# A change to a kernel

A Trainium2 kernel in raw Bass. Each change is traced through the code before it is run; then its result is given, and at the end why.

## The inputs

From the reference program:

~~~python
kernel_name = 'mk_metaformer_d2_conv_nhwc256_r4_c0e1d2'
~~~

The reference program's inputs, by name, type and shape:

~~~text
x: float32 [32, 16, 16, 64]
L0_conv_w1: float32 [3, 3, 64, 64]
L0_conv_b1: float32 [64]
L0_conv_w2: float32 [3, 3, 64, 64]
L0_conv_b2: float32 [64]
L0_ffn_router_w: float32 [8, 64]
L0_ffn_w1: float32 [8, 64, 64]
L0_ffn_b1: float32 [8, 64]
L0_ffn_w2: float32 [8, 64, 64]
L0_ffn_b2: float32 [8, 64]
L1_conv_Wd: float32 [8, 64, 64]
L1_conv_Wc: float32 [64, 512]
L1_conv_bc: float32 [64]
L1_ffn_Wr: float32 [64, 8]
L1_ffn_br: float32 [8]
L1_ffn_W1: float32 [8, 64, 64]
L1_ffn_b1: float32 [8, 64]
L1_ffn_g1: float32 [8, 64]
L1_ffn_be1: float32 [8, 64]
L1_ffn_m1: float32 [8, 64]
L1_ffn_v1: float32 [8, 64]
L1_ffn_W2: float32 [8, 64, 64]
L1_ffn_b2: float32 [8, 64]
L1_ffn_g2: float32 [8, 64]
L1_ffn_be2: float32 [8, 64]
L1_ffn_m2: float32 [8, 64]
L1_ffn_v2: float32 [8, 64]
L1_ffn_Wo: float32 [8, 64, 64]
L1_ffn_bo: float32 [8, 64]
~~~

## The kernel

This version passes the check below. Parts that the changes do not touch are left out, as marked.

~~~python
from contextlib import ExitStack
import concourse.bass as bass
from concourse import mybir
ALU = mybir.AluOpType
ACT = mybir.ActivationFunctionType
AX = mybir.AxisListType
F32 = mybir.dt.float32
F32R = mybir.dt.float32r
P = 128
B, H, W, C = 32, 16, 16, 64
E = 8
T = 4
# ... lines 13 to 38 left out
def rep(ap, axis, n):
    shape = list(ap.shape)
    shape[axis] = n
    return ap.broadcast_to(shape)
def metaformer_kernel(nc, a, out):
    ctx = ExitStack()
    with ctx:
# ... lines 46 to 52 left out
        bank = [pair[i // 2][:, i % 2, :] for i in range(8)]
# ... lines 54 to 61 left out
        ident = sb("ident", [P, P])
# ... lines 63 to 157 left out
        S = sem
# ... lines 159 to 161 left out
        consts, consts_v, zeroed = S("consts"), S("consts_v"), S("zeroed")
# ... lines 163 to 167 left out
        conv_wT, conv_wTs, conv_v, conv_vs = S("conv_wT"), S("conv_wTs"), S("conv_v"), S("conv_vs")
# ... lines 169 to 173 left out
        tok_var_over = S("tok_var_over")
        tok_twice_std = S("tok_twice_std")
        tok_rstd_ready = S("tok_rstd_ready")
        tok_bias_ready = S("tok_bias_ready")
        tok_share_1 = S("tok_share_1")
        tok_share = S("tok_share")
        tok_normed_scalar = S("tok_normed_scalar")
        tok_centred_pool = S("tok_centred_pool")
        tok_normed_pool = S("tok_normed_pool")
        rows_T = S("rows_T")
        rows_T_copied = S("rows_T_copied")
        trace_done = S("trace_done")
        trace_ready = S("trace_ready")
        rtrace_ready = S("rtrace_ready")
        trace_scaled = S("trace_scaled")
        root_trace = S("root_trace")
        gram_done = S("gram_done")
        A_ready = S("A_ready")
        ones_set = S("ones_set")
        ns_square = [S(f"ns_square{g}") for g in range(NG)]
        ns_q = [S(f"ns_q{g}") for g in range(NG)]
        ns_cube = [S(f"ns_cube{g}") for g in range(NG)]
        ns_p = [S(f"ns_p{g}") for g in range(NG)]
        third_vec = S("third_vec")
        third_applied = S("third_applied")
        fourth_vec = S("fourth_vec")
        y_terms = S("y_terms")
        y_ready = S("y_ready")
        conv1_done = S("conv1_done")
        conv1_relu = S("conv1_relu")
        conv2_done = S("conv2_done")
        conv2_tanh = S("conv2_tanh")
        gate_rows_ready = S("gate_rows_ready")
        gate_in_psum = S("gate_in_psum")
        gate_ready = S("gate_ready")
        first_x1 = S("first_x1")
        gated = S("gated")
        x1_ready = S("x1_ready")
        moe_slot_stats = S("moe_slot_stats")
        moe_mean_var = S("moe_mean_var")
        moe_var_eps = S("moe_var_eps")
        moe_rstd_ready = S("moe_rstd_ready")
        moe_centred = S("moe_centred")
        moe_normed = S("moe_normed")
        moe_residual = S("moe_residual")
        tok_T = S("tok_T")
        tok_T_copied = S("tok_T_copied")
        logits_done = S("logits_done")
        route_step = S("route_step")
        route_tanh = S("route_tanh")
        c_T = S("c_T")
        c_copied = S("c_copied")
        c_written = [S(f"c_written{h}") for h in range(2)]
        c_spread = [S(f"c_spread{k}") for k in range(KP)]
        hidden_done = S("hidden_done")
        hidden_gelu = S("hidden_gelu")
        hidden_scaled = S("hidden_scaled")
        second_done = S("second_done")
        moe_y_copied = S("moe_y_copied")
        moe_y_back = S("moe_y_back")
        moe_added = S("moe_added")
        ln_summed = [S(f"ln_summed{st}") for st in range(2)]
        ln_centred = [S(f"ln_centred{st}") for st in range(2)]
        ln_squared = [S(f"ln_squared{st}") for st in range(2)]
        ln_var_ready = [S(f"ln_var_ready{st}") for st in range(2)]
        ln_rstd_ready = [S(f"ln_rstd_ready{st}") for st in range(2)]
        ln_normed = [S(f"ln_normed{st}") for st in range(2)]
        ln_last_normed, ln_eps = S("ln_last_normed"), S("ln_eps")
        mix_T = S("mix_T")
        mix_padded = S("mix_padded")
        conv_done = S("conv_done")
        conv_copied = S("conv_copied")
        mix_back_done = S("mix_back_done")
        mix_added = S("mix_added")
        ffn_T = S("ffn_T")
        ffn_T_copied = S("ffn_T_copied")
        batch_sum = S("batch_sum")
        rt_tensor = S("rt_tensor")
        rt_logits = S("rt_logits")
        rt_vector = S("rt_vector")
# ... lines 254 to 259 stand in the diff
        const_added = S("const_added")
        layer1_done = S("layer1_done")
        layer1_relu = S("layer1_relu")
        layer2_done = S("layer2_done")
        layer2_scaled = S("layer2_scaled")
        layer3_done = S("layer3_done")
        ffn_y_copied = S("ffn_y_copied")
        ffn_y_back = S("ffn_y_back")
        ffn_added = S("ffn_added")
        stored = S("stored")
        x_dram = a["x"].rearrange("b h w c -> (b h w c)").rearrange("(i p n) -> p i n", p=P, n=T * C)
        o_dram = out.rearrange("b h w c -> (b h w c)").rearrange("(i p n) -> p i n", p=P, n=T * C)
        def blk(t, b):
            return t[:, bass.ds(2 * b, 2), :].rearrange("p i (t c) -> p (i t) c", c=C)
        COL_TRACE, COL_THIRD, COL_FOURTH, COL_C1, COL_C2, COL_INV, COL_OVER = 272, 288, 292, 296, 300, 320, 336
        SCALAR_SLOTS = 6
        THIRD = [2.25 ** k / 3.0 for k in range(ROUNDS + 2)]
        ROUTE = 16
        def halves(j):
            return slice(C * j, C * (j + 1))
        def group(g):
            return slice(GP * g, GP * (g + 1))
        def state(g, n):
            return bank[g][:, 0:GP * (C + 1)].rearrange("p (i c) -> p i c", c=C + 1)[:, :, 0:n]
        inv_std, var_over = ([bank[gr][:, at:at + 16] for gr in range(NG)] for at in (COL_INV, COL_OVER))
        block = ctx.enter_context(nc.Block())
        @block.sync
        def _(sp):
            for half in range(2):
                first = slice(GP // 2 * half, GP // 2 * (half + 1))
                sp.dma_start(x[:, first, :], x_dram[:, first, :]).then_inc(x_first[half], 16)
            for g in range(1, NG):
                sp.dma_start(x[:, GP * g:GP * (g + 1), :], x_dram[:, GP * g:GP * (g + 1), :]).then_inc(x_in[g], 16)
            sp.wait_ge(zeroed, 2)
            for name in VECS:
                sp.dma_start(vec_rows[ROW[name]:ROW[name] + KP, :],
                             a[name].rearrange("(k two) h -> k (two h)", two=2)).then_inc(w_vec, 16)
            for half in range(2):
                s = slice(C * half, C * (half + 1))
                sp.dma_start(vec_rows[ROW_GB1:ROW_GB1 + 1, s], a["L0_conv_b1"].rearrange("(a c) -> a c", a=1)).then_inc(w_vec, 16)
                sp.dma_start(vec_rows[ROW_GB2:ROW_GB2 + 1, s], a["L0_conv_b2"].rearrange("(a c) -> a c", a=1)).then_inc(w_vec, 16)
                sp.dma_start(vec_rows[ROW_ROUTER:ROW_B1, s], a["L0_ffn_router_w"]).then_inc(w_vec, 16)
                sp.dma_start(vec_rows[ROW_B1:NROWS, s], a["L0_ffn_b1"]).then_inc(w_vec, 16)
                sp.dma_start(vec_rows[ROW_BC:ROW_BC + 1, s], a["L1_conv_bc"].rearrange("(a c) -> a c", a=1)).then_inc(w_vec, 16)
            for half in range(2):
                s = slice(C * half, C * (half + 1))
                sp.dma_start(wd[s, :, :], a["L1_conv_Wd"].rearrange("(k two) c e -> two c k e", two=2)[half]).then_inc(w_conv, 16)
            sp.dma_start(wc[:, :, :], a["L1_conv_Wc"].rearrange("o (d e) -> o d e", d=8)).then_inc(w_conv, 16)
            for half in range(2):
                s = slice(C * half, C * (half + 1))
                sp.dma_start(gw1[s, :], a["L0_conv_w1"][1, 1]).then_inc(w_gate, 16)
                sp.dma_start(gw2[s, :], a["L0_conv_w2"][1, 1]).then_inc(w_gate, 16)
            for half in range(2):
                s = slice(C * half, C * (half + 1))
                sp.dma_start(f2[s, :, :], a["L1_ffn_W2"].rearrange("(k two) h o -> two h k o", two=2)[half]).then_inc(w_f2, 16)
            for half in range(2):
                s = slice(C * half, C * (half + 1))
                sp.dma_start(w1f[s, :].rearrange("p (e h) -> p e h", e=E), a["L0_ffn_w1"].rearrange("e c h -> c e h")).then_inc(w_moe, 16)
                sp.dma_start(w2[s, :, :], a["L0_ffn_w2"].rearrange("e h c -> h e c")).then_inc(w_moe, 16)
            for th in range(2):
                for it in range(T):
                    first = C * th + it
                    sp.dma_start(b2m[first:first + T * (E - 1) + 1:T, it, :], a["L0_ffn_b2"]).then_inc(w_moe, 16)
            for half in range(2):
                s = slice(C * half, C * (half + 1))
                sp.dma_start(f1f[s, :].rearrange("p (e h) -> p e h", e=E), a["L1_ffn_W1"].rearrange("e c h -> c e h")).then_inc(w_ffn, 16)
                sp.dma_start(fo[s, :, :], a["L1_ffn_Wo"].rearrange("(k two) h c -> two h k c", two=2)[half]).then_inc(w_ffn, 16)
                sp.dma_start(fo2[s, :, :], a["L1_ffn_Wo"].rearrange("e h c -> h e c")).then_inc(w_ffn, 16)
            for part in range(2):
                sp.dma_start(bo[E * part:E * (part + 1), :], a["L1_ffn_bo"]).then_inc(w_ffn, 16)
            sp.dma_start(wr[:, :], a["L1_ffn_Wr"]).then_inc(w_ffn, 16)
            sp.dma_start(br[:, :], rep(a["L1_ffn_br"].rearrange("(a e) -> a e", a=1), 0, P)).then_inc(w_ffn, 16)
            for b in range(NB):
                sp.wait_ge(c_written[b % 2], 32 * (b // 2 + 1))
                for k in range(KP):
                    wait(sp, hidden_scaled, KP * (b - 2) + k + 1)
                    wait(sp, c_spread[k], 32 * b)
                    for th in range(2):
                        sp.dma_start(spread[b % 2][halves(th), 2 * k:2 * k + 2, :, :].rearrange("p e i n -> p (e i n)"),
                                     rep(c_dram.ap()[b, th, 2 * k:2 * k + 2].rearrange("(a e) n -> a (e n)", a=1), 0, C)).then_inc(c_spread[k], 16)
# ... lines 340 to 358 left out
        def _(pool):
            g = nc.gpsimd
            g.memset(neg_half[:, :], -0.5).then_inc(consts, 1)
            g.memset(pos_half[:, :], 0.5).then_inc(consts, 1)
            g.memset(vec_rows[:, :], 0.0).then_inc(zeroed, 1)
            g.memset(b2m[:, :, :], 0.0).then_inc(zeroed, 1)
            g.memset(ident[:, :], 0.0).then_inc(consts, 1)
            g.memset(half_ident[:, :], 0.0).then_inc(consts, 1)
            g.memset(half_mean[:, :], 0.0).then_inc(consts, 1)
            g.memset(sel_f[:, :, :], 0.0).then_inc(consts, 1)
            g.memset(same_img[:, :], 0.0).then_inc(consts, 1)
            for e in range(E):
                g.memset(rank[:, :].rearrange("p (h e r) -> p h e r", h=2, e=E)[:, :, e, :], float(E - e)).then_inc(consts, 1)
            pool.wait_ge(consts, 15)
            g.memset(same_img[0:C, 0:C], 1.0).then_inc(consts, 1)
            pool.wait_ge(consts, 16)
            g.memset(same_img[C:P, C:P], 1.0).then_inc(consts, 1)
            pool.wait_ge(consts, 17)
# ... lines 377 to 379 left out
            fill(ident[:, :], 1.0, 0, [[-1, P]]).then_inc(consts, 1)
            n = 18
            for tile, value, step in ((half_ident, 0.5, (0, -C)), (half_mean, 1.0 / B, (0, -C, C))):
                for base in step:
                    pool.wait_ge(consts, n)
                    fill(tile[:, :], value, base, [[-1, tile.shape[1]]]).then_inc(consts, 1)
                    n += 1
            for base in (0, -E):
                pool.wait_ge(consts, n)
                fill(sel_f[:, :, :].rearrange("p k (u h) -> p k u h", u=2), 1.0, base, [[-2, KP], [-1, 2], [0, C]]).then_inc(consts, 1)
# ... lines 390 to 394 left out
            def tok_over(col):
                return rep(col.rearrange("p (n o) -> p n o", o=1), 2, C)
# ... lines 397 to 449 left out
            def moe_x1(b):
# ... lines 451 to 454 left out
                gb = rep(gate[:, 2 * b:2 * b + 2, :].rearrange("p i (o c) -> p i o c", o=1), 2, T)
# ... lines 456 to 467 left out
            def moe_sub(b):
# ... lines 469 to 472 left out
                g.tensor_tensor(xc[:, :, :], blk(x, b), rep(mv[:, 0:T2, 0].rearrange("p (n o) -> p n o", o=1), 2, C),
                                ALU.subtract).then_inc(moe_centred, 1)
            def moe_mult(b):
# ... lines 476 to 481 left out
                g.tensor_tensor(xnb[:, b % 2].rearrange("p (t i) c -> p t i c", i=2), xc[:, :, :].rearrange("p (i t) c -> p t i c", i=2),
                                rep(rstd[:, 0:T2].rearrange("p (i t o) -> p t i o", i=2, o=1), 3, C), ALU.mult).then_inc(moe_normed, 1)
# ... lines 484 to 517 left out
            def ffn_normed(b):
# ... lines 519 to 521 left out
                rs_ = rep(ln_rstd[:, 1, b % 2, :].rearrange("p (i t o) -> p t i o", i=2, o=1), 3, C)
# ... lines 523 to 542 left out
            ct = rep(ctab[:, :].rearrange("p (o n) -> p o n", o=1), 1, 2)
# ... lines 544 to 546 left out
        def _(dve):
            v = nc.vector
            def over(col, n, c=C):
                return rep(col.rearrange("p (n o) -> p n o", o=1), 2, c)
# ... lines 551 to 645 left out
            def moe_mult(b):
# ... lines 647 to 651 left out
                v.tensor_tensor(xnb[:, u].rearrange("p (t i) c -> p t i c", i=2), xc[:, :, :].rearrange("p (i t) c -> p t i c", i=2),
                                rep(rstd[:, 0:T2].rearrange("p (i t o) -> p t i o", i=2, o=1), 3, C), ALU.mult).then_inc(moe_normed, 1)
            def route(b, n):
# ... lines 655 to 657 left out
                bc = lambda col: rep(col.rearrange("p (h r o) -> p h r o", h=2, o=1), 3, E)
# ... lines 659 to 733 left out
            def ln_mult(st, b):
# ... lines 735 to 739 left out
                rs_ = rep(ln_rstd[:, st, b % 2, :].rearrange("p (i t o) -> p t i o", i=2, o=1), 3, C)
# ... lines 741 to 765 left out
            def x1_gated(b):
                dve.wait_ge(gate_ready, 1)
                gx = blk(xn, 0).rearrange("p (i t) c -> p i t c", t=T)
                gb = rep(gate[:, 0:2, :].rearrange("p i (o c) -> p i o c", o=1), 2, T)
# ... lines 770 to 1018 left out
            brb = rep(br[:, :].rearrange("p (o e) -> p o e", o=1), 1, T)
# ... lines 1020 to 1037 left out
            def ffn_scale(n):
# ... lines 1039 to 1045 left out
                for u in range(2):
                    h = pair_of("layer2", n)[:, u, :].rearrange("p (j n) -> p j n", j=2)
                    w = rep(wspread[:, k, u].rearrange("p (o t) n -> p o (t n)", o=1), 1, 2)
# ... lines 1049 to 1067 left out
        def _(act_e):
# ... lines 1069 to 1102 left out
            def wd_copy():
                act_e.wait_ge(conv_wT, 1)
                for half in range(2):
                    s.activation(wdT[:, :, half, :], bank[4][0:C, :].rearrange("p (d c) -> p d c", d=8), ACT.Copy).then_inc(conv_wTs, 1)
            def wc_copy():
                act_e.wait_ge(conv_wT, 2)
                s.activation(wcT[:, :, :].rearrange("p d c -> p (d c)"), bank[5][0:C, :], ACT.Copy).then_inc(conv_wTs, 1)
# ... lines 1110 to 1112 left out
            def sel_copy():
                act_e.wait_ge(consts, 25)
# ... lines 1115 to 1306 left out
        def _(pe):
# ... lines 1308 to 1311 left out
            def rows_out(gr, c):
# ... lines 1313 to 1315 left out
                for i in range(GP):
                    last = t.transpose(bank[4 + c][:, P * i:P * (i + 1)], xn[:, GP * gr + i, P * c:P * (c + 1)], ident[:, :])
                last.then_inc(rows_T, 1)
            def gram(gr):
                pe.wait_ge(rows_T_copied, 2 * gr + 2)
                pe.wait_ge(trace_ready, gr + 1)
                for i in range(GP):
                    for c in range(2):
                        for j in range(2):
                            img = xT[:, gr % 2, c, P * i + C * j:P * i + C * (j + 1)]
                            last = t.matmul(state(gr, C)[halves(j), i, :], img, img, start=(c == 0), stop=(c == 1))
                last.then_inc(gram_done, 1)
            def square(gr, k):
                if k:
                    pe.wait_ge(ns_p[gr], k)
                else:
                    pe.wait_ge(A_ready, gr + 1)
                n = C if k == 2 else C + 1
                for i in range(GP):
                    for j in range(2):
                        last = t.matmul(state(gr, n)[halves(j), i, :], Pm[halves(j), GP * gr + i, 0:C], Pm[halves(j), GP * gr + i, 0:n],
                                        start=True, stop=True)
                last.then_inc(ns_square[gr], 1)
            def cube(gr, k):
                pe.wait_ge(ns_q[gr], k + 2)
                n = C if k % 2 else C + 1
                for i in range(GP):
                    for j in range(2):
                        last = t.matmul(state(gr, n)[halves(j), i, :], Pm[halves(j), GP * gr + i, 0:C], Qm[halves(j), GP * gr + i, 0:n],
                                        start=True, stop=True)
                last.then_inc(ns_cube[gr], 1)
            def third(gr):
                pe.wait_ge(ns_q[gr], ROUNDS + 2)
                for i in range(GP):
                    for j in range(2):
                        last = t.matmul(bank[gr][halves(j), COL_THIRD + i:COL_THIRD + i + 1], Pm[halves(j), GP * gr + i, 0:C],
                                        Qm[halves(j), GP * gr + i, C:C + 1], start=True, stop=True)
                last.then_inc(third_vec, 1)
            def fourth(gr):
                pe.wait_ge(third_applied, gr + 1)
                for i in range(GP):
                    for j in range(2):
                        last = t.matmul(bank[gr][halves(j), COL_FOURTH + i:COL_FOURTH + i + 1], Qm[halves(j), GP * gr + i, 0:C],
                                        cvec[halves(j), GP * gr + i:GP * gr + i + 1], start=True, stop=True)
                last.then_inc(fourth_vec, 1)
            def gate_conv1(gr):
                pe.wait_ge(y_ready, gr + 1)
                pe.wait_ge(w_gate, W_GATE)
                for j in range(2):
                    last = t.matmul(bank[gr][halves(j), COL_C1:COL_C1 + GP], gw1[halves(j), :], yv[halves(j), group(gr)], start=True, stop=True)
                last.then_inc(conv1_done, 1)
            def gate_conv2(gr):
                pe.wait_ge(conv1_relu, gr + 1)
                for j in range(2):
                    last = t.matmul(bank[gr][halves(j), COL_C2:COL_C2 + GP], gw2[halves(j), :], g1[halves(j), group(gr)], start=True, stop=True)
                last.then_inc(conv2_done, 1)
            def gate_spread(gr):
                pe.wait_ge(gate_rows_ready, gr + 1)
                t.matmul(bank[gr][:, 0:GP * C], same_img[:, :], gspread[:, group(gr), :].rearrange("p i c -> p (i c)"),
                         start=True, stop=True).then_inc(gate_in_psum, 1)
            def vecs_out():
                pe.wait_ge(w_vec, W_VEC)
                t.transpose(bank[7][:, 0:NROWS], vec_rows[:, :], ident[0:NROWS, 0:NROWS]).then_inc(vecs_ready, 1)
            def wd_out():
                pe.wait_ge(w_conv, W_CONV)
                pe.wait_ge(rows_T_copied, 2 * NG - 1)
                for k in range(4):
                    last = t.transpose(bank[4][0:C, P * k:P * (k + 1)], wd[:, k, :], ident[:, :])
                last.then_inc(conv_wT, 1)
            def wc_out():
                pe.wait_ge(rows_T_copied, 2 * NG)
                for d in range(8):
                    last = t.transpose(bank[5][0:C, C * d:C * (d + 1)], wc[:, d, :], ident[0:C, 0:C])
                last.then_inc(conv_wT, 1)
            def conv_product():
                pe.wait_ge(conv_wTs, 3)
                for d in range(8):
                    last = t.matmul(bank[4][:, C * d:C * (d + 1)], wdT[:, d, :, :].rearrange("p o c -> p (o c)"),
                                    wcT[:, d, :], start=True, stop=True)
                last.then_inc(conv_v, 1)
            def scale2_out():
                pe.wait_ge(bn_step, 10)
                pe.wait_ge(c_copied, NB)
                for k in range(KP):
# ... lines 1400 to 1405 stand in the diff
                for j in range(T):
                    last = t.transpose(bank[6][:, P * j:P * (j + 1)], xnb[:, b % 2, 2 * j:2 * j + 2, :].rearrange("p i c -> p (i c)"), ident[:, :])
                last.then_inc(tok_T, 1)
            def moe_logits(b):
                pe.wait_ge(tok_T_copied, b + 1)
                wait(pe, c_copied, b)
                if b == 0:
                    pe.wait_ge(router_ready, 2)
                o = bank[7][:, 0:T2 * E].rearrange("p (h e i u) -> p h u i e", h=2, e=E, i=2)
                for j in range(T):
                    last = t.matmul(o[:, j // 2, j % 2], xs[:, b % 3, P * j:P * (j + 1)], router[:, :, :], start=True, stop=True)
                last.then_inc(logits_done, 1)
            def moe_c(b):
                pe.wait_ge(route_step, ROUTE * (b + 1))
                t.transpose(bank[7][:, P:2 * P], cw[:, :, :].rearrange("p h q -> p (h q)"), ident[:, :]).then_inc(c_T, 1)
            def moe_first(b, k):
                N = KP * b + k
                wait(pe, hidden_scaled, N - 1)
                if N == 0:
                    pe.wait_ge(w_moe, W_MOE)
                if N < 2:
                    pe.wait_ge(gate_ready, 2 * N + 2)
                if k == 0:
                    pe.wait_ge(tok_T_copied, b + 1)
                for u in range(2):
                    e = 2 * k + u
                    for i in range(2):
                        for th in range(2):
                            last = t.matmul(pair[N % 2][halves(th), i, 2 * P * u:2 * P * (u + 1)], w1f[halves(i), C * e:C * (e + 1)],
                                            xs[halves(i), b % 3, 2 * P * th:2 * P * (th + 1)], start=True, stop=True)
                last.then_inc(hidden_done, 1)
            def moe_bias(b):
                wait(pe, moe_y_copied, b)
                if b == 0:
                    pe.wait_ge(conv_vs, 1)
                    pe.wait_ge(conv_wTs, 3)
                pe.wait_ge(c_copied, b + 1)
                for u in range(2):
                    for th in range(2):
                        for i in range(2):
                            t.matmul(pair[2][halves(i), th, P * u:P * (u + 1)], b2m[halves(th), 2 * i + u, :], cT[halves(th), b % 2, :],
                                     start=(u == 0), stop=False)
            def moe_second(b, k):
                N = KP * b + k
                if k == 0:
                    moe_bias(b)
                pe.wait_ge(hidden_scaled, N + 1)
                for u in range(2):
                    for th in range(2):
                        for i in range(2):
                            last = t.matmul(pair[2][halves(i), th, 0:2 * P], w2[halves(th), 2 * k + u, :], scaled[halves(th), N % 3, u, i, :],
                                            start=False, stop=(k == KP - 1 and u == 1))
                last.then_inc(second_done, 1)
            def moe_back(b):
                pe.wait_ge(moe_y_copied, b + 1)
                wait(pe, tok_T_copied, min(b + 4, NB))
                if b == NB - 1:
                    pe.wait_ge(f2_scaled, 2)
                o = bank[7 if b == NB - 1 else 6].rearrange("p (i t c) -> p t i c", i=2, t=T)
                for j in range(T):
                    last = t.transpose(o[:, j], yTs[:, P * j:P * (j + 1)], ident[:, :])
                last.then_inc(moe_y_back, 1)
            def mix_x(b):
                pe.wait_ge(ln_normed[0], b + 1)
                wait(pe, mix_padded, b)
                if b == 0:
                    pe.wait_ge(moe_added, NB - 1)
                for j in range(T):
                    last = t.transpose(bank[6][:, P * j:P * (j + 1)], ln_x[:, 0, b % 2, 2 * j:2 * j + 2, :].rearrange("p i c -> p (i c)"), ident[:, :])
                last.then_inc(mix_T, 1)
            def ffn_x(b):
                if b < NB - 2:
                    pe.wait_ge(ln_normed[1], b + 1)
                else:
                    pe.wait_ge(ln_last_normed, b - NB + 3)
                wait(pe, ffn_T_copied, b - 1)
                if b == 1:
                    pe.wait_ge(rt_vector, R_U16)
                o = bank[2 + b % 2].rearrange("p (j t n) -> p t j n", j=2, t=T)
                for j in range(T):
                    last = t.transpose(o[:, j], ln_x[:, 1, b % 2, 2 * j:2 * j + 2, :].rearrange("p i c -> p (i c)"), ident[:, :])
                last.then_inc(ffn_T, 1)
            def mix_conv(b):
                pe.wait_ge(mix_padded, b + 1)
                wait(pe, conv_copied, b - 1)
                if b == 1:
                    pe.wait_ge(moe_added, NB)
                rows = [xp[halves(i), b % 2].rearrange("p r j w -> p (r j) w") for i in range(2)]
                for d, (dx, dy) in enumerate(DIRECTIONS):
                    for i in range(2):
                        src = rows[i][:, 2 * (1 - dy):2 * (1 - dy + H), 1 - dx:1 - dx + W].rearrange("p a (q h u) -> p h a q u", h=2, u=2)
                        for half in range(2):
                            last = t.matmul(pair[2 * (b % 2)][halves(half), i, 0:2 * P], vconv[halves(i), d, :], src[:, half],
                                            start=(d == 0), stop=(d == 7))
                last.then_inc(conv_done, 1)
            def mix_back(b):
                pe.wait_ge(conv_copied, b + 1)
                wait(pe, mix_added, b)
                o = bank[7].rearrange("p (i h u c) -> p i u h c", i=2, h=2, u=2)
                for i in range(2):
# ... lines 1506 to 1521 stand in the diff
            gram(1)
            square(0, 2)
            square(1, 0)
            cube(0, 2)
            traces(2)
# ... lines 1527 to 1532 stand in the diff
            cube(1, 1)
            fourth(0)
            traces(3)
            square(1, 2)
            gate_conv1(0)
            gram(2)
            gate_conv2(0)
            cube(1, 2)
            rows_out(3, 0)
            square(2, 0)
            gate_spread(0)
            rows_out(3, 1)
            square(1, 3)
            cube(2, 0)
            gram(3)
            third(1)
            square(2, 1)
            fourth(1)
            square(3, 0)
            cube(2, 1)
            gate_conv1(1)
            cube(3, 0)
            square(2, 2)
            gate_conv2(1)
            moe_x(0)
            square(3, 1)
            cube(2, 2)
            gate_spread(1)
            cube(3, 1)
            moe_logits(0)
            square(2, 3)
            square(3, 2)
            third(2)
            cube(3, 2)
            fourth(2)
            square(3, 3)
            gate_conv1(2)
            moe_first(0, 0)
            third(3)
# ... lines 1572 to 1588 stand in the diff
                    moe_first(b, 0)
                    if b + 1 < NB:
                        moe_c(b + 1)
                    moe_second(b - 1, 2)
                    moe_first(b, 1)
                    moe_second(b - 1, 3)
                    if b + 2 < NB:
                        moe_logits(b + 2)
                    elif b == NB - 2:
                        scale2_out()
                moe_first(b, 2)
                if b == 0:
                    moe_logits(2)
                moe_second(b, 0)
                if b:
                    moe_back(b - 1)
                moe_first(b, 3)
                moe_second(b, 1)
                if b + 3 < NB:
                    moe_x(b + 3)
            mix_x(0)
            moe_second(NB - 1, 2)
            moe_second(NB - 1, 3)
            moe_back(NB - 1)
            pe.wait_ge(hidden_gelu, 8 * NB)
            pe.wait_ge(hidden_scaled, KP * NB)
            pe.wait_ge(b2_sel, 4)
            pe.wait_ge(w_ffn, W_FFN)
            for k in range(KP):
                last = t.matmul(bank[3][0:2 * E, 0:C], b2sel[:, k, :, :].rearrange("p s e -> p (s e)"), fo[:, k, :],
                                start=(k == 0), stop=(k == KP - 1))
            last.then_inc(rt_tensor, 1)
            for b in range(NB):
                if b + 1 < NB:
                    mix_x(b + 1)
                mix_conv(b)
                if b >= 1:
                    mix_back(b - 1)
                if b >= 3:
                    ffn_x(b - 3)
            def ffn1(m):
                b, k, n = m // KP, m % KP, m - AHEAD
                if k == 0:
                    pe.wait_ge(ffn_T_copied, b + 1)
                if m < 2:
                    pe.wait_ge(conv_copied, NB - 1 + m)
                elif n <= 0:
                    pe.wait_ge(layer1_relu, m - 1)
                elif n == 1:
                    pe.wait_ge(rt_vector, R_CTAB)
                    pe.wait_ge(rt_copied_scalar, 2)
                elif n > KP + 1 and n % KP == 2:
                    pe.wait_ge(layer1_relu, m)
                elif n > KP + 1 and n % KP == 3:
                    pe.wait_ge(ffn_added, n // KP)
                else:
                    pe.wait_ge(layer2_scaled, 2 * (n - 1))
                for r in range(2):
                    for u in range(2):
                        e = 2 * k + u
                        last = t.matmul(pair_of("layer1", m)[halves(u), r, :], f1f[halves(r), C * e:C * (e + 1)], xs_ffn[halves(r), b, :],
                                        start=True, stop=True)
                last.then_inc(layer1_done, 1)
            def ffn2(n):
                k = n % KP
                pe.wait_ge(layer1_relu, n + 1)
                if n == 0:
                    pe.wait_ge(ffn_T_copied, NB)
                else:
                    pe.wait_ge(layer1_relu, min(n + AHEAD, KP * NB))
                if n > KP + 1 and n % KP == 2:
                    pe.wait_ge(layer2_scaled, 2 * n)
                elif n + AHEAD >= KP * NB:
                    pe.wait_ge(layer2_scaled, 2 * (n - 1))
                    pe.wait_ge(ffn_added, (n - 2) // KP - 1)
                for u in range(2):
                    for r in range(2):
                        last = t.matmul(pair_of("layer2", n)[halves(r), u, :], f2[halves(u), k, :], hid1[n % SLOTS][halves(u), r, :],
                                        start=True, stop=True)
                last.then_inc(layer2_done, 1)
# ... lines 1669 to 1682 left out
            def ffn_back(b):
# ... lines 1684 to 1686 left out
                for r in range(2):
                    for j in range(2):
                        last = t.transpose(o[:, r, j], yTf[:, r, P * j:P * (j + 1)], ident[:, :])
# ... lines 1690 to 1695 left out
            def weights_out(k):
                for u in range(2):
                    one = rep(sel[0:2 * E, k, C * u:C * u + 1], 1, P)
# ... lines 1699 to 1720 left out
            for j in range(T):
                last = t.transpose(bank[7][0:C, P * j:P * (j + 1)], feat[:, j, :], ident[:, :])
# ... lines 1723 to 1732 left out
            for j in range(T):
                last = t.transpose(bank[7][0:2 * E, P * j:P * (j + 1)], whl[:, j, :, :].rearrange("p s e -> p (s e)").bitcast(F32), ident[:, :])
# ... lines 1735 to 1784 left out
~~~

## The check

Each version is built for the chip and then run in the instruction-level simulator with its race detector on. The run must end, and the outputs must be finite and agree with the reference within bounds. A version can fail by a data race, a semaphore race, a deadlock, NaN or inf, wrong values, a read of memory that it has not written, or a refusal by the build. The simulator fills memory that was never written with NaN and refuses most reads of bytes that still belong to an earlier tile.

## Change 1, to the kernel above

~~~diff
--- before.py
+++ after.py
@@ -254,6 +254,7 @@
         rt_scalar = S("rt_scalar")
         rt_exp_table = S("rt_exp_table")
         gelu_table = S("gelu_table")
+        early_unread = S("early_unread")
         rt_spread = S("rt_spread")
         rt_copied_vector = S("rt_copied_vector")
         rt_copied_scalar = S("rt_copied_scalar")
@@ -1400,6 +1401,8 @@
                     last = t.transpose(bank[7][:, P * k:P * (k + 1)], rep(bn2[:, 0, k:k + 1], 1, P), ident[:, :])
                 last.then_inc(s2_spread, 1)
             def moe_x(b):
+                if b == 0:
+                    pe.wait_ge(early_unread, 3)
                 pe.wait_ge(moe_normed, b + 1)
                 wait(pe, tok_T_copied, b)
                 wait(pe, moe_added, b - 3)
@@ -1506,16 +1509,31 @@
                     for u in range(2):
                         last = t.transpose(o[:, i, u], cvs[:, b % 2, i, u, :], ident[:, :])
                 last.then_inc(mix_back_done, 1)
-            pe.wait_ge(consts, 24)
+            def unread(out, columns):
+                times = rep(ident[:, :].rearrange("p (o c) -> p o c", o=1), 1, columns // P)
+                return t.matmul(out[:, 0:columns].rearrange("p (o c) -> p o c", c=P), ident[:, :], times, start=True, stop=True)
+            def early_keep(n):
+                unread(bank[6], 2 * P).then_inc(early_unread, 1)
+            def late_keep(n):
+                pe.wait_ge(conv_wTs, 3)
+                unread(bank[5], 2 * P)
+            def warm_clock():
+                pe.wait_ge(consts, 18)
+                for n in range(5):
+                    unread(bank[6], 4 * P)
+                pe.wait_ge(consts, 24)
+            warm_clock()
             traces(0)
             rows_out(0, 0)
             rows_out(0, 1)
+            early_keep(0)
             gram(0)
             vecs_out()
             square(0, 0)
             traces(1)
             rows_out(1, 0)
             cube(0, 0)
+            early_keep(1)
             rows_out(1, 1)
             square(0, 1)
             cube(0, 1)
@@ -1527,6 +1545,7 @@
             cube(1, 0)
             square(0, 3)
             rows_out(2, 0)
+            early_keep(2)
             square(1, 1)
             third(0)
             rows_out(2, 1)
@@ -1572,17 +1591,20 @@
             gate_conv2(2)
             moe_c(0)
             fourth(3)
+            late_keep(0)
             gate_spread(2)
             moe_x(1)
             gate_conv1(3)
             wd_out()
+            wc_out()
             gate_conv2(3)
-            wc_out()
             moe_logits(1)
             gate_spread(3)
             conv_product()
+            late_keep(1)
             moe_x(2)
             moe_c(1)
+            late_keep(2)
             moe_first(0, 1)
             for b in range(NB):
                 if b:
~~~

### Trace

1. The diff, in order.
   - New semaphore `early_unread`.
   - `moe_x(0)` gains `pe.wait_ge(early_unread, 3)` on the tensor queue.
   - New helpers: `unread` (an identity matmul into a bank), `early_keep` (bank 6, 256 columns, increments `early_unread`), `late_keep` (waits `conv_wTs` >= 3, then bank 5, 256 columns), `warm_clock` (waits `consts` >= 18, five matmuls of 512 columns into bank 6, then waits `consts` >= 24).
   - `early_keep(0)` goes after `rows_out(0, 1)`, `early_keep(1)` after `cube(0, 0)`, `early_keep(2)` after `rows_out(2, 0)`.
   - `late_keep(0)` goes after `fourth(3)`. `wc_out()` moves from behind `gate_conv2(3)` to directly behind `wd_out()`. `late_keep(1)` goes after `conv_product()`, `late_keep(2)` after `moe_c(1)`.

2. Semaphore count. One more is allocated, of 256 per NeuronCore by the Trainium skill's architecture page. The listed names, groups included, come to roughly 120 to 140, with some left out. One more is a small growth, and nothing printed sits near the limit.

3. Is `ident` written when `warm_clock` reads it at `consts` >= 18? The increments on the pool queue are `neg_half` 1, `pos_half` 2, then `ident`, `half_ident`, `half_mean`, `sel_f`, `same_img` giving 7, and eight `rank` memsets giving 15. `pool.wait_ge(consts, 15)` precedes 16, `wait_ge(consts, 16)` precedes 17, and `wait_ge(consts, 17)` precedes `fill(ident[:, :], 1.0, 0, [[-1, P]])`, which gives 18. The next fill waits for `n = 18`. So 18 can be reached only by the `ident` fill, and no other printed increment can fill it. The read is ordered, and the value is determined.

4. Shapes of `unread`. `ident` is [128, 128]. Rearranged with o=1 it is [128, 1, 128], and `rep` on axis 1 gives [128, 4, 128] or [128, 2, 128]. The output is `out[:, 0:512]` as [128, 4, 128], or 256 columns as [128, 2, 128]. 512 fp32 are exactly one 2 KiB bank. The moving operand has 512 columns, and a repeat step of 0 lies in a later dim, not in the partition dim. Both SBUF operands start at partition 0. The operands are legal.

5. Could bank 6 be in use by another engine at `early_keep` 0, 1 or 2? Beside the new matmuls of `warm_clock` and `early_keep`, the printed users on the tensor queue up to then are `gram`, `square` and `cube` in `bank[gr]` (0 to 3), `rows_out` in `bank[4 + c]` (4 and 5) and `vecs_out` in bank 7. The body of `traces` is left out, but `COL_TRACE` is a column beside the other `bank[gr]` columns. The first printed bank 6 data is written by `moe_x(0)` on the same tensor queue. Matmuls complete in program order by the TensorE page of the Trainium skill, and each write here is `start=True`, so the later transposes simply overwrite. No reader of the unread values is printed.

6. Can `moe_x(0)` see `early_unread` = 3? The tensor queue runs `early_keep(0)` to 1, `early_keep(1)` to 2 and `early_keep(2)` to 3. All three are issued before `moe_x(0)`, which stands after `gate_conv2(1)`. Their own prerequisites are only queue position. The wait is met.

7. Does moving `wc_out()` ahead of `gate_conv2(3)` break something? `wc_out` waits `rows_T_copied` >= 8 with NG = 4 groups, and `gram(3)` has already waited `rows_T_copied` >= 2*3+2 = 8 much earlier. It then writes bank 5, whose last `rows_out` contents were read by those copies. `gate_conv2(3)` waits on `conv1_relu` 4, for which `gate_conv1(3)` is issued earlier. The move alone holds up nothing.

8. What meets `late_keep`'s wait? The line is `pe.wait_ge(conv_wTs, 3)`. The printed increments of `conv_wTs` are in `wd_copy`, two of them (one per half), after `act_e.wait_ge(conv_wT, 1)`, and in `wc_copy`, one, after `act_e.wait_ge(conv_wT, 2)`. That totals 3, which agrees with the 3 in `conv_product` and `moe_bias`. So the value 3 needs all three copies and hence `conv_wT` = 2.

9. Who raises `conv_wT`? `wd_out` ends with `last.then_inc(conv_wT, 1)` and `wc_out` does too. Both run on the tensor queue. Is either called before `late_keep(0)`? The issue sequence from `warm_clock()` on is printed or stands in the diff: traces, rows_out, early_keep, gram, square, cube, vecs_out, third, fourth, the gate functions, `moe_x(0)`, `moe_logits(0)`, `moe_first(0, 0)`, `moe_c(0)`, `fourth(3)`. None of these is `wd_out` or `wc_out`. Their only calls come after: `late_keep(0)`, `gate_spread(2)`, `moe_x(1)`, `gate_conv1(3)`, `wd_out()`, `wc_out()`.

10. Values at `late_keep(0)`: `conv_wT` = 0, so `wd_copy` on the scalar queue could not pass its wait for `conv_wT` >= 1, and `conv_wTs` = 0. The tensor queue is held at `conv_wTs` >= 3. The queue issues in order, and a wait at its head keeps `wd_out` from issuing. The reorder window named on the TensorE page pulls only LDWEIGHTS ahead, and it does not carry a later matmul or its increment past a semaphore wait. The cycle is tensor wait, then scalar copies, then `wd_out`/`wc_out` behind the tensor wait. Could a left-out line raise `conv_wTs`? With an extra increment before that of `wc_copy`, the 3 of `conv_product` would no longer cover both `wd_copy` halves and `wc_copy`, whose outputs it reads. The printed lines give exactly three.

11. The remaining calls. `late_keep(1)` after `conv_product()` finds `conv_wTs` = 3 already waited for. Bank 5 was read last by `wc_copy`, which that value covers, and `conv_product` writes bank 4 only. `late_keep(2)` is alike, and `moe_bias(0)` writes banks 4 and 5 later on the same queue with `start=True` over the columns it needs. These two would be sound, but they are never reached.

12. Weighing. The first keep-matmuls, the `early_unread` handshake and the `wc_out` move all close. `late_keep(0)` waits for a count whose producers depend on transposes issued later on its own queue. It does not depend on timing: every schedule stops there, with `gate_spread(2)` never issued. No data race or semaphore race was found ahead of it. The forecast is a hang at `late_keep(0)`.

Verdict before the run: it deadlocks (chance of passing: 2 in 100).

### Result

The version deadlocked.

~~~text
DeadlockException: Deadlock detected!
simulate(): machine quiescent with 22 timeline(s) still parked — deadlock:
  core 0 I-1034: parked on SemWait { wait: SyncWait { sync_type: semaphore, id: 194, ant_name: Some("logits_done"), wait_mode: sem_ge_imm, wait_value: Some(2), wait_reg: None }, receive_overhead_ns: 7 }
  core 0 I-119: parked on SemWait { wait: SyncWait { sync_type: semaphore, id: 200, ant_name: Some("c_written1"), wait_mode: sem_ge_imm, wait_value: Some(32), wait_reg: None }, receive_overhead_ns: 0 }
  core 0 I-2080: parked on SemWait { wait: SyncWait { sync_type: semaphore, id: 180, ant_name: Some("gate_in_psum"), wait_mode: sem_ge_imm, wait_value: Some(3), wait_reg: None }, receive_overhead_ns: 8 }
  core 0 I-3092: parked on SemWait { wait: SyncWait { sync_type: semaphore, id: 127, ant_name: Some("conv_wTs"), wait_mode: sem_ge_imm, wait_value: Some(3), wait_reg: None }, receive_overhead_ns: 29 }
[cut]
~~~

## Trying a fix

Step 10 found it: `I-3092`, parked on `conv_wTs` at 3, is `late_keep(0)`, ahead of `wd_out` and `wc_out`. The repair supplies bank 5's actual release there, `rows_T_copied` at `2 * NG`, and keeps the old wait for later calls, which follow `conv_product`.

~~~diff
--- before.py
+++ after.py
@@ -1516,5 +1516,8 @@
                 unread(bank[6], 2 * P).then_inc(early_unread, 1)
             def late_keep(n):
-                pe.wait_ge(conv_wTs, 3)
+                if n:
+                    pe.wait_ge(conv_wTs, 3)
+                else:
+                    pe.wait_ge(rows_T_copied, 2 * NG)
                 unread(bank[5], 2 * P)
             def warm_clock():
~~~

`gram(3)` already waited for the same count of `rows_T_copied`, so `late_keep(0)` proceeds and `wd_out` and `wc_out` can issue. Its write to bank 5 comes before `wc_out` on the same queue and after the row copies. The remaining risk is a left-out user of bank 5 or bank 6, or a fault that the deadlock hid. Against that, `wc_out` already takes bank 5 on this same wait, so a pass is likely. Chance of passing: 88 in 100.

The patched version passed the check.

The run confirms that the patch cures the hang and that no further fault appears in the check; the patched version was not run on a chip. It gives up no overlap and no keep. `gram(3)` has already waited for the count in the new branch, and `conv_product()` for the count in the other, so neither wait adds order.

## Why change 1 failed

The rule, read from the code, is that a wait cannot be met by increments that need, directly or through another engine, an instruction queued behind that wait. Before the change the tensor queue's first wait for the full count of `conv_wTs` stood in `conv_product()`, behind `wd_out()` and `wc_out()`, which feed the copies. By the order of the queue given in step 10, a chip would hang too (not run).

The trace in hindsight. The forecast was right. Steps 8 to 10 decided it.

Step 2 is false in "nothing printed sits near the limit". The message gives `gate_in_psum` 180, `logits_done` 194 and `c_written1` 200, which match consecutive numbering of the printed names. Carried on with KP = 4, `stored` is 254, close to 256.

Step 11 is false in "with `start=True` over the columns it needs". `start=(u == 0)` covers only columns 0 to 127. Columns 128 to 255 use `start=False` and overwrite because the `u == 0` matmul into the same bank and partition half has cleared the bits there.

Step 5 leaned on the left-out body of `traces`. The patched version, which keeps the `warm_clock`, `early_keep` and `wc_out` edits, passed, which settles these for the check as a whole.

To carry over. When a semaphore wait is inserted into an in-order engine queue, trace the count it needs back through every engine that helps to raise it, and check that each instruction of that chain on the same queue is issued before the wait.
